# A change to a kernel

A Trainium2 kernel in Tile for eight cores. Each change is traced through the code before it is run; then its result is given, and at the end why.

## The inputs

From the reference program:

~~~python
kernel_name = 'mk_flamingo_gated_d2_seqx_r4_ef8174'
~~~

The reference program's inputs, by name, type and shape, before any split over the cores:

~~~text
x: bfloat16 [16, 112, 256]
ctx_1024: bfloat16 [16, 375, 256]
g_xattn: bfloat16 [2]
g_ffn: bfloat16 [2]
L0_xattn_ln_gamma: bfloat16 [256]
L0_xattn_ln_beta: bfloat16 [256]
L0_xattn_w_q: bfloat16 [256, 1024]
L0_xattn_w_kv: bfloat16 [256, 2048]
L0_xattn_w_out: bfloat16 [1024, 256]
L0_xattn_b_out: bfloat16 [256]
L0_xattn_gate: bfloat16 [1]
L0_ffn_w_freq_real: bfloat16 [256, 256]
L0_ffn_w_freq_imag: bfloat16 [256, 256]
L0_ffn_bias: bfloat16 [256]
L1_xattn_Wq: bfloat16 [256, 256]
L1_xattn_bq: bfloat16 [256]
L1_xattn_Wk: bfloat16 [256, 256]
L1_xattn_bk: bfloat16 [256]
L1_xattn_Wv: bfloat16 [256, 256]
L1_xattn_bv: bfloat16 [256]
L1_ffn_scale: bfloat16 [256]
L1_ffn_gate_w: bfloat16 [16, 256]
L1_ffn_gate_b: bfloat16 [16]
L1_ffn_mlp1_w: bfloat16 [16, 512, 256]
L1_ffn_mlp1_b: bfloat16 [16, 512]
L1_ffn_mlp2_w: bfloat16 [16, 256, 256]
L1_ffn_mlp2_b: bfloat16 [16, 256]
~~~

## The kernel

This version passes the check below. Lines that stand in the diff are not repeated here, as marked.

~~~python
# ... lines 1 to 13 stand in the diff
SK = 375
KC = 125
# ... lines 16 to 22 stand in the diff
    n = np.arange(D)
    ang = 2 * np.pi * ((n[:, None] * n[None, :]) % D) / D
    c, s = np.cos(ang), np.sin(ang)
    return np.stack([c, s, -s], axis=1).astype(np.float16)
def kernel(tc, ins, outs):
    nc = tc.nc
    out = outs[0]
    V, SC, PL, PE, SP = nc.vector, nc.scalar, nc.gpsimd, nc.tensor, nc.sync
    dft_d = nc.inline_tensor(_dft_constants(), name="dft_consts")
    ident_d = nc.inline_tensor(np.eye(128).astype(ml_dtypes.bfloat16), name="ident_const")
    with (
        tc.sbuf_pool(name="cst", bufs=1) as cst,
        tc.sbuf_pool(name="wk", bufs=2) as wk,
        tc.psum_pool(name="psum", bufs=5) as psp,
        tc.psum_pool(name="psc", bufs=2) as psc,
        tc.psum_pool(name="psy", bufs=1) as psy,
    ):
        def ps(shape, dt=F32):
# ... lines 41 to 48 stand in the diff
                eng.dma_start(out=t[:], in_=dram[:].rearrange("(k p) -> p k", p=128))
            return t
        def bcast(eng, name, dram, n, parts):
# ... lines 52 to 147 stand in the diff
        SP.dma_start(out=dft[:], in_=dft_d[:, :, :].rearrange("(k p) t n -> p k t n", p=128))
        SP.dma_start(out=wre[:], in_=ins["L0_ffn_w_freq_real"][:, :].rearrange("(k p) n -> p k n", p=128))
# ... lines 150 to 164 stand in the diff
        l1wqT = ct([128, 2, D], BF, "l1wqT")
# ... lines 166 to 172 stand in the diff
        for g in range(E // EG):
            t1 = ct([128, 2, EG * 512], BF, f"w1T{g}")
            SP.dma_start_transpose(out=t1[:], in_=w1d[g * EG * 512:(g + 1) * EG * 512, :])
            t2 = ct([128, 2, EG * 256], BF, f"w2T{g}")
# ... lines 177 to 182 stand in the diff
        def scaled(name, src, c):
            t = ct([S, D], F32, name)
            PL.tensor_scalar(out=t[:], in0=src[:], scalar1=c[0:S, :], scalar2=None, op0=ALU.mult)
            return t
# ... lines 187 to 203 stand in the diff
                    PE.matmul(out=p[:], lhsT=wkv[:, kk, oc * 128:(oc + 1) * 128], rhs=ctxT[:, kk, b, :],
                              start=kk == 0, stop=kk == 1)
                V.tensor_copy(out=kT[:, b, oc, :], in_=p[:])
            def vproj(i):
                hf, c = divmod(i, NC3)
                p = ps([KC, 8, 64])
                for kk in range(2):
                    PE.matmul(out=p[:], lhsT=ctxT[:, kk, b, c * KC:(c + 1) * KC],
# ... lines 212 to 223 stand in the diff
                p = ps([128, 4, 65])
                for hh in range(4):
                    h = g * 4 + hh
                    for c in range(NC3):
# ... lines 228 to 243 stand in the diff
                    for i in range(NC3):
                        vproj(pr2 * NC3 + i)
# ... lines 246 to 267 stand in the diff
        wqk = ct([128, 2, D], FH, "wqk")
        bqk = ct([128, 2], F32, "bqk")
# ... lines 270 to 279 stand in the diff
                            PE.matmul(out=p[:], lhsT=w[:, kk, oc * 128:(oc + 1) * 128], rhs=dft[:, kk, t, :],
                                      start=n == 0, stop=n == 3)
# ... lines 282 to 288 stand in the diff
                        PE.matmul(out=p[:], lhsT=a[:, kk, nk * 128:(nk + 1) * 128], rhs=dft[:, kk, t, :],
                                  start=n == 0, stop=n == 3)
# ... lines 291 to 317 stand in the diff
            for j in range(2):
                for t in range(2):
                    PE.transpose(out=p[:, 2 + j * 2 + t, :], in_=b1v[:, j, t, :], identity=ident[0:E, 0:E])
# ... lines 321 to 434 stand in the diff
            w1 = w1T[e // EG][:].rearrange("p k (e i t) -> p k e t i", e=EG, t=2)
            w2 = w2T[e // EG][:].rearrange("p k (e h) -> p k e h", e=EG)
            el = e % EG
            if nb == 1:
                p = ps([128, 2, 2, n])
                hp = [p[:, 0, :, :], p[:, 1, :, :]]
            else:
                hp = [ps([128, 2, n])[:], ps([128, 2, n])[:]]
            for t in (1, 0):
                for j in range(2):
# ... lines 445 to 468 stand in the diff
            for i, b in enumerate(bs):
                left[b] -= 1
# ... lines 471 to 512 stand in the diff
~~~

## The check

Each version is built for the chip and then run in the instruction-level simulator with its race detector on. The run must end, and the outputs must be finite and agree with the reference within bounds. A version can fail by a data race, a semaphore race, a deadlock, NaN or inf, wrong values, a read of memory that it has not written, or a refusal by the build. The simulator fills memory that was never written with NaN and refuses most reads of bytes that still belong to an earlier tile. Tile gives a tile its slot at its first write; tiles of one tag take their slots in the order in which the code first writes them, while other ready work may be reordered; a deadlock over slots is found when the kernel is built. The race detector takes semaphore waits and drains, with what follows from them, as order. Queue order serves between TensorE's matmuls and transposes, except in the row-tile case below; on another engine it does not order a compute instruction's write after an earlier compute instruction's read, whatever the distance. It also counts as data races, when nothing orders them, two engines on one PSUM bank and 32-partition quadrant, reads included; two matmuls from different row tiles of one tiling mode into one bank and quadrant; and two Pool instructions in which different Q7 cores both read or both write the same 16 partitions, the cores being counted from each operand's start partition. A wait on an engine's compute instruction covers its earlier compute instructions. Most reads of SBUF or PSUM bytes last written under another tensor's name are refused, padding included.

## Change 1, to the kernel above

~~~diff
--- before.py
+++ after.py
@@ -1,13 +1,14 @@
 import ml_dtypes
 import numpy as np
-import concourse.bass as bass
 from concourse import mybir
 CORES = ("core_a", "core_b", "hbm")
 BF = mybir.dt.bfloat16
 F32 = mybir.dt.float32
 FH = mybir.dt.float16
+I32 = mybir.dt.int32
 ALU = mybir.AluOpType
 ACT = mybir.ActivationFunctionType
+AX = mybir.AxisListType
 NB = 2
 S = 112
 D = 256
@@ -16,7 +17,13 @@
 NC3 = 3
 NH = 16
 E = 16
+EG = 4
+K = 8
 EPS = 1e-5
+EPS2 = EPS * EPS / (1.0 + EPS)
+KAPPA = (1.0 + EPS) ** -0.5
+GROUPS = [list(range(8))]
+SUM_LO, SUM_HI = 1e-25, 1e25
 def input_shard_spec():
     return {"x": (CORES, None, None), "ctx_1024": (CORES, None, None)}
 def _dft_constants():
@@ -41,8 +48,13 @@
             return psp.tile(shape, dt, name="ps", tag="ps")
         def pc(shape, dt=F32):
             return psc.tile(shape, dt, name="pc", tag="pc")
+        made = {}
         def ct(shape, dt, name):
-            return cst.tile(shape, dt, name=name)
+            if name not in made:
+                made[name] = cst.tile(shape, dt, name=name)
+            return made[name]
+        def wt(shape, dt, name, bufs=2, tag=None):
+            return wk.tile(shape, dt, name=name, bufs=bufs, tag=tag or name)
         def colvec(eng, name, dram):
             t = ct([128, 2], BF, name)
             with nc.allow_non_contiguous_dma(reason="small per-partition vector"):
@@ -52,96 +64,117 @@
             t = ct([parts, n], BF, name)
             eng.dma_start(out=t[:], in_=dram[:].unsqueeze(0).to_broadcast([parts, n]))
             return t
+        def order_after(inst, first):
+            if first is not None:
+                tc.add_manual_dep(inst.ins, first.ins.name,
+                                  mybir.DependencyInfo(mybir.DependencyClass.NoSync, mybir.DependencyReason.DATA),
+                                  reason="one activation table set at a time")
+        x = ct([S, NB, D], BF, "x")
+        SC.dma_start(out=x[:], in_=ins["x"][:, :, :].rearrange("b p d -> p b d"))
         ident = ct([128, 128], BF, "ident")
-        ctx = ct([KC, NB * NC3, D], BF, "ctx")
-        x = ct([S, NB, D], BF, "x")
+        SP.dma_start(out=ident[:], in_=ident_d[:, :])
+        ctx = [ct([KC, NC3, D], BF, f"ctx{b}") for b in range(NB)]
         wq = ct([128, 2, 1024], BF, "wq")
         wkv = ct([128, 2, 2048], BF, "wkv")
         wout = ct([128, 8, D], BF, "wout")
-        SC.dma_start(out=x[:], in_=ins["x"][:, :, :].rearrange("b p d -> p b d"))
-        SP.dma_start(out=ident[:], in_=ident_d[:, :])
-        SP.dma_start(out=ctx[:], in_=ins["ctx_1024"][:, :, :].rearrange("b (c p) d -> p (b c) d", p=KC))
+        wkv_d = ins["L0_xattn_w_kv"][:, :].rearrange("(k p) n -> p k n", p=128)
+        def load_ctx(b):
+            SP.dma_start(out=ctx[b][:], in_=ins["ctx_1024"][b, :, :].rearrange("(c p) d -> p c d", p=KC))
+        def load_wkv(lo):
+            SP.dma_start(out=wkv[:, :, lo:lo + 512], in_=wkv_d[:, :, lo:lo + 512])
+        load_ctx(0)
+        load_wkv(0)
+        SP.dma_start(out=wq[:], in_=ins["L0_xattn_w_q"][:, :].rearrange("(k p) n -> p k n", p=128))
+        load_wkv(1024)
+        load_wkv(512)
+        load_wkv(1536)
+        load_ctx(1)
         gamma = colvec(PL, "gamma", ins["L0_xattn_ln_gamma"])
         beta = colvec(PL, "beta", ins["L0_xattn_ln_beta"])
-        SC.dma_start(out=wq[:], in_=ins["L0_xattn_w_q"][:, :].rearrange("(k p) n -> p k n", p=128))
-        wkv_d = ins["L0_xattn_w_kv"][:, :].rearrange("(k p) n -> p k n", p=128)
-        SP.dma_start(out=wkv[:, :, 0:512], in_=wkv_d[:, :, 0:512])
-        SP.dma_start(out=wkv[:, :, 1024:1536], in_=wkv_d[:, :, 1024:1536])
-        SP.dma_start(out=wkv[:, :, 512:1024], in_=wkv_d[:, :, 512:1024])
-        SP.dma_start(out=wkv[:, :, 1536:2048], in_=wkv_d[:, :, 1536:2048])
-        gx = bcast(SC, "gx", ins["g_xattn"], 2, 128)
-        gf = bcast(SC, "gf", ins["g_ffn"], 2, 128)
-        gt = bcast(SC, "gt", ins["L0_xattn_gate"], 1, 128)
-        identh = ct([128, 128], FH, "identh")
-        V.tensor_copy(out=identh[:], in_=ident[:])
-        nhalf = ct([128, 2], F32, "nhalf")
+        zz = ct([128, 640], BF, "zz")
+        V.memset(zz[:], 0.0)
+        nhalf = ct([128, 1], F32, "nhalf")
         V.memset(nhalf[:], -0.5)
+        scr = ct([128, 1], F32, "scr")
+        SC.activation(out=scr[:], in_=zz[:, 0:1], func=ACT.Exp)
         qbd = ct([128, NB, 8, 2, S], FH, "qbd")
         V.memset(qbd[:], 0.0)
         v = ct([KC, NB, NC3, NH, 65], BF, "v")
         V.memset(v[:, :, :, :, 64:65], 1.0)
         v1 = ct([KC, NB, NC3, 257], BF, "v1")
         V.memset(v1[:, :, :, 256:257], 1.0)
-        th = ct([128, 5], F32, "th")
-        SC.activation(out=th[:, 0:2], in_=gx[:], func=ACT.Tanh)
-        SC.activation(out=th[:, 2:4], in_=gf[:], func=ACT.Tanh)
-        SC.activation(out=th[:, 4:5], in_=gt[:], func=ACT.Tanh)
-        def stats(src):
-            st = wk.tile([S, 6], F32, name="bnst")
+        identh = ct([128, 128], FH, "identh")
+        V.tensor_copy(out=identh[:], in_=ident[:])
+        yb = psy.tile([128, NB, D], F32, name="yb")
+        ys = [yb[0:S, b, :] for b in range(NB)]
+        def zero_matmul():
+            PE.matmul(out=yb[:], lhsT=zz[:, 0:128], rhs=zz[:, 128:640], start=True, stop=False, skip_group_check=True)
+        for _ in range(8):
+            zero_matmul()
+        def stats(src, name="bnmv"):
+            st = wt([S, 6], F32, "bnst")
             V.bn_stats(out=st[:], in_=src)
-            mv = wk.tile([S, 2], F32, name="bnmv", bufs=4)
+            mv = wt([S, 2], F32, name, bufs=4) if name == "bnmv" else ct([S, 2], F32, name)
             V.bn_aggr(out=mv[:], in_=st[:])
             return mv
-        def rsqrt(src):
-            n = src.shape[-1]
-            r = wk.tile([S, 2], F32, name="rstd", bufs=4)
-            PL.tensor_tensor(out=r[:, 0:n], in0=src, in1=nhalf[0:S, 0:n], op=ALU.pow)
+        def rsqrt(var, eps, name="rstd"):
+            r = wt([S, 1], F32, name, bufs=4) if name == "rstd" else ct([S, 1], F32, name)
+            ve = wt([S, 1], F32, "ve", bufs=4)
+            V.tensor_scalar(out=ve[:], in0=var, scalar1=eps, scalar2=None, op0=ALU.add)
+            PL.tensor_tensor(out=r[:], in0=ve[:], in1=nhalf[0:S, :], op=ALU.pow)
             return r
-        def affine(src, a, b):
-            t = wk.tile([S, 1], F32, name="veps", bufs=4)
-            V.tensor_scalar(out=t[:], in0=src, scalar1=a, scalar2=b, op0=ALU.mult, op1=ALU.add)
-            return t
-        def normalize(dst, src, mv, r):
-            V.tensor_scalar(out=dst, in0=src, scalar1=mv[:, 0:1], scalar2=r, op0=ALU.subtract, op1=ALU.mult)
-        def transpose2(src, evac):
+        def normalize(src, mv, r):
+            xn = wt([S, D], FH, "xn")
+            V.tensor_scalar(out=xn[:], in0=src, scalar1=mv[:, 0:1], scalar2=r[:], op0=ALU.subtract, op1=ALU.mult)
+            return xn
+        def transpose2(src):
             p = pc([128, 2, S], FH)
             for kk in range(2):
                 PE.transpose(out=p[:, kk, :], in_=src[:, kk * 128:(kk + 1) * 128], identity=identh[0:S, 0:S])
-            evac(p)
+            return p
         xnT = ct([128, 2, NB, S], FH, "xnT")
+        gk = ct([128, 2], F32, "gk")
+        PL.tensor_scalar(out=gk[:], in0=gamma[:], scalar1=KAPPA, scalar2=None, op0=ALU.mult)
+        xns = []
         for b in range(NB):
             mv = stats(x[:, b, :])
-            ve = affine(mv[:, 1:2], 1.0 + EPS, EPS * EPS)
-            r = rsqrt(ve[:])
-            xn = wk.tile([S, D], FH, name="xn")
-            normalize(xn[:], x[:, b, :], mv, r[:, 0:1])
-            def ev(p, b=b):
-                for kk in range(2):
-                    V.tensor_scalar(out=xnT[:, kk, b, :], in0=p[:, kk, :], scalar1=gamma[:, kk:kk + 1],
-                                    scalar2=beta[:, kk:kk + 1], op0=ALU.mult, op1=ALU.add)
-            transpose2(xn, ev)
+            xns.append(normalize(x[:, b, :], mv, rsqrt(mv[:, 1:2], EPS2)))
+        def x_transposed(b):
+            p = transpose2(xns[b])
+            V.tensor_scalar(out=xnT[:, 0, b, :], in0=p[:, 0, :], scalar1=gk[:, 0:1], scalar2=beta[:, 0:1], op0=ALU.mult, op1=ALU.add)
+            SC.activation(out=xnT[:, 1, b, :], in_=p[:, 1, :], func=ACT.Identity, scale=gk[:, 1:2], bias=beta[:, 1:2])
         ctxT = ct([128, 2, NB, SK], BF, "ctxT")
-        for b in range(NB):
+        def ctx_transposed(b):
             for kk in range(2):
-                p = ps([128, NC3, 128], BF)
+                p = pc([128, NC3, 128], BF)
                 for c in range(NC3):
-                    PE.transpose(out=p[:, c, 0:KC], in_=ctx[:, b * NC3 + c, kk * 128:(kk + 1) * 128],
-                                 identity=ident[0:KC, 0:KC])
-                cp = V.tensor_copy if kk else SC.copy
-                cp(out=ctxT[:, kk, b, :].rearrange("p (c n) -> p c n", c=NC3), in_=p[:, :, 0:KC])
-        for o2 in range(4):
-            p = ps([128, 2, NB, S])
-            for oo in range(2):
-                oc = o2 * 2 + oo
-                for kk in range(2):
-                    PE.matmul(out=p[:, oo, :, :], lhsT=wq[:, kk, oc * 128:(oc + 1) * 128], rhs=xnT[:, kk, :, :],
-                              start=kk == 0, stop=kk == 1)
-            for hf in range(2):
-                rows = slice(hf * 64, hf * 64 + 64)
-                cp = V.tensor_copy if hf else SC.copy
-                cp(out=qbd[rows, :, o2 * 2:o2 * 2 + 2, hf, :].rearrange("p b o s -> p o b s"), in_=p[rows, :, :, :])
+                    PE.transpose(out=p[:, c, 0:KC], in_=ctx[b][:, c, kk * 128:(kk + 1) * 128], identity=ident[0:KC, 0:KC])
+                SC.copy(out=ctxT[:, kk, b, :].rearrange("p (c n) -> p c n", c=NC3), in_=p[:, :, 0:KC])
+        def queries(b, pool):
+            for o2 in range(2):
+                p = pool([128, 4, S])
+                for oo in range(4):
+                    oc = o2 * 4 + oo
+                    for kk in range(2):
+                        PE.matmul(out=p[:, oo, :], lhsT=wq[:, kk, oc * 128:(oc + 1) * 128], rhs=xnT[:, kk, b, :],
+                                  start=kk == 0, stop=kk == 1)
+                for hf in range(2):
+                    rows = slice(hf * 64, hf * 64 + 64)
+                    cp = V.tensor_copy if o2 else SC.copy
+                    cp(out=qbd[rows, b, o2 * 4:o2 * 4 + 4, hf, :], in_=p[rows, :, :])
+        ctx_transposed(0)
+        x_transposed(0)
+        queries(0, pc)
+        gx = bcast(SC, "gx", ins["g_xattn"], 2, 128)
+        gf = bcast(SC, "gf", ins["g_ffn"], 2, 128)
+        gt = bcast(SC, "gt", ins["L0_xattn_gate"], 1, 128)
         SP.dma_start(out=wout[:], in_=ins["L0_xattn_w_out"][:, :].rearrange("(k p) n -> p k n", p=128))
-        bout = bcast(SP, "bout", ins["L0_xattn_b_out"], D, S)
+        bout = bcast(PL, "bout", ins["L0_xattn_b_out"], D, S)
+        fbias = bcast(PL, "fbias", ins["L0_ffn_bias"], D, S)
+        bq = colvec(PL, "bq", ins["L1_xattn_bq"])
+        bv = bcast(PL, "bv", ins["L1_xattn_bv"], D, S)
+        rsc = colvec(PL, "rsc", ins["L1_ffn_scale"])
+        gbias = bcast(PL, "gbias", ins["L1_ffn_gate_b"], E, S)
         dft = ct([128, 2, 3, D], FH, "dft")
         wre = ct([128, 2, D], BF, "wre")
         wim = ct([128, 2, D], BF, "wim")
@@ -150,15 +183,10 @@
         SP.dma_start(out=wim[:], in_=ins["L0_ffn_w_freq_imag"][:, :].rearrange("(k p) n -> p k n", p=128))
         l1wv = ct([128, 2, D], BF, "l1wv")
         SP.dma_start(out=l1wv[:], in_=ins["L1_xattn_Wv"][:, :].rearrange("(k p) n -> p k n", p=128))
-        fbias = bcast(PL, "fbias", ins["L0_ffn_bias"], D, S)
-        bq = colvec(PL, "bq", ins["L1_xattn_bq"])
-        bv = bcast(PL, "bv", ins["L1_xattn_bv"], D, S)
-        rsc = colvec(SP, "rsc", ins["L1_ffn_scale"])
         gw = ct([E, D], BF, "gw")
         SP.dma_start(out=gw[:], in_=ins["L1_ffn_gate_w"][:, :])
         b1 = ct([E, 512], BF, "b1")
         SP.dma_start(out=b1[:], in_=ins["L1_ffn_mlp1_b"][:, :])
-        gbias = bcast(SP, "gbias", ins["L1_ffn_gate_b"], E, S)
         b2 = ct([128, D], BF, "b2")
         V.memset(b2[:], 0.0)
         SP.dma_start(out=b2[0:E, :], in_=ins["L1_ffn_mlp2_b"][:, :])
@@ -166,7 +194,6 @@
         SP.dma_start_transpose(out=l1wqT[:], in_=ins["L1_xattn_Wq"][:, :])
         l1wkT = ct([128, 2, D], BF, "l1wkT")
         SP.dma_start_transpose(out=l1wkT[:], in_=ins["L1_xattn_Wk"][:, :])
-        EG = 4
         w1T, w2T = [], []
         w1d = ins["L1_ffn_mlp1_w"][:, :, :].rearrange("e i h -> (e i) h")
         w2d = ins["L1_ffn_mlp2_w"][:, :, :].rearrange("e h i -> (e h) i")
@@ -177,6 +204,10 @@
             SP.dma_start_transpose(out=t2[:], in_=w2d[g * EG * 256:(g + 1) * EG * 256, :])
             w1T.append(t1)
             w2T.append(t2)
+        th = ct([128, 5], F32, "th")
+        SC.activation(out=th[:, 0:2], in_=gx[:], func=ACT.Tanh)
+        SC.activation(out=th[:, 2:4], in_=gf[:], func=ACT.Tanh)
+        SC.activation(out=th[:, 4:5], in_=gt[:], func=ACT.Tanh)
         c0 = ct([128, 1], F32, "c0")
         PL.tensor_tensor(out=c0[:], in0=th[:, 0:1], in1=th[:, 4:5], op=ALU.mult)
         c1, c2, c3 = th[:, 2:3], th[:, 1:2], th[:, 3:4]
@@ -187,17 +218,38 @@
         bout_s = scaled("bout_s", bout, c0)
         xb0 = []
         for b in range(NB):
-            t = ct([S, D], F32, f"xb0_{b}")
+            t = ct([S, D], FH, f"xb0_{b}")
             PL.tensor_tensor(out=t[:], in0=x[:, b, :], in1=bout_s[:], op=ALU.add)
             xb0.append(t)
         fb_s = scaled("fb_s", fbias, c1)
         bv_s = scaled("bv_s", bv, c2)
+        rk = ct([128, 2], F32, "rk")
+        PL.tensor_scalar(out=rk[:], in0=rsc[:], scalar1=KAPPA, scalar2=None, op0=ALU.mult)
+        cth = ct([128, 1], F32, "cth")
+        V.memset(cth[:], 0.851 * 7.0)
+        ones = ct([128, 128], BF, "ones")
+        V.memset(ones[:], 1.0)
+        rts = [ct([S, 128], BF, f"rt{b}") for b in range(NB)]
+        for b in range(NB):
+            V.memset(rts[b][:], 0.0)
+        top4 = ct([S, 8], F32, "top4")
+        V.memset(top4[:], 3.2e38)
+        rcall = ct([S, NB, 17], F32, "rcall")
         kT = ct([128, NB, 8, SK], FH, "kT")
-        x1s, x1fs = [None] * NB, [None] * NB
-        def attention(b):
-            pT = wk.tile([KC, 8 * NC3 * 2 * S + 16], BF, name="pT", tag=f"pT{b}", bufs=1)
+        x1p = [None] * NB
+        def negated_max_rows(mx, n):
+            mxb = wt([S, 128], BF, "mxb", bufs=1)
+            V.memset(mxb[:], 0.0)
+            V.tensor_copy(out=mxb[:, 0:n], in_=mx)
+            p = ps([128, S], BF)
+            PE.transpose(out=p[:], in_=mxb[:], identity=ident[0:S, 0:S])
+            t = wt([16, S], BF, "mxT", bufs=1)
+            V.tensor_scalar(out=t[:], in0=p[0:16, :], scalar1=-1.0, scalar2=None, op0=ALU.mult)
+            return t
+        def attention(b, safe=False):
+            pT = wt([KC, 8 * NC3 * 2 * S + 16], BF, "pT", bufs=1, tag=f"pT{b}")
             V.memset(pT[:, 8 * NC3 * 2 * S:], 0.0)
-            att = wk.tile([S, NH, 64], FH, name="att")
+            att = wt([S, NH, 64], FH, "att")
             def kproj(oc):
                 p = ps([128, SK])
                 for kk in range(2):
@@ -212,12 +264,27 @@
                               rhs=wkv[:, kk, 1024 + hf * 512:1024 + (hf + 1) * 512], start=kk == 0, stop=kk == 1)
                 cp = V.tensor_copy if i % 2 else SC.copy
                 cp(out=v[:, b, c, hf * 8:hf * 8 + 8, 0:64], in_=p[:])
+            shift = None
+            def shifts():
+                mx = wt([S, NH], F32, "mx", bufs=1)
+                for h in range(NH):
+                    p = ps([S, SK])
+                    PE.matmul(out=p[:], lhsT=qbd[:, b, h // 2, h % 2, :], rhs=kT[:, b, h // 2, :], start=True, stop=True)
+                    V.reduce_max(out=mx[:, h:h + 1], in_=p[:], axis=AX.X)
+                neg = negated_max_rows(mx[:], NH)
+                t = wt([16, NH, S], BF, "shift", bufs=1)
+                for h in range(NH):
+                    V.tensor_scalar(out=t[:, h, :], in0=neg[:], scalar1=ident[0:16, h:h + 1], scalar2=None, op0=ALU.mult)
+                return t
             def scores(u):
                 p = ps([KC, 2, 2 * S])
                 for t in range(2):
                     pr, c = divmod(u * 2 + t, NC3)
                     PE.matmul(out=p[:, t, :], lhsT=kT[:, b, pr, c * KC:(c + 1) * KC], rhs=qbd[:, b, pr, :, :],
-                              start=True, stop=True)
+                              start=True, stop=not safe)
+                    if safe:
+                        PE.matmul(out=p[:, t, :], lhsT=ones[0:16, 0:KC], rhs=shift[:, pr * 2:pr * 2 + 2, :],
+                                  start=False, stop=True)
                 SC.activation(out=pT[:, u * 4 * S:(u + 1) * 4 * S], in_=p[:].rearrange("p a s -> p (a s)"),
                               func=ACT.Exp, scale=0.125)
             def values(g):
@@ -228,16 +295,21 @@
                         off = ((h // 2) * NC3 + c) * 2 * S + (h % 2) * S
                         PE.matmul(out=p[:, hh, :], lhsT=pT[:, off:off + 128], rhs=v[:, b, c, h, :],
                                   start=c == 0, stop=c == 2)
-                rc = wk.tile([S, 4], F32, name="rc")
-                V.reciprocal(out=rc[:], in_=p[0:S, :, 64])
+                rc = rcall[:, b, g * 4:g * 4 + 4]
+                V.reciprocal(out=rc, in_=p[0:S, :, 64])
                 V.tensor_tensor(out=att[:, g * 4:g * 4 + 4, :], in0=p[0:S, :, 0:64],
-                                in1=rc[:].unsqueeze(2).to_broadcast([S, 4, 64]), op=ALU.mult)
-            kproj(0)
-            kproj(1)
+                                in1=rc.unsqueeze(2).to_broadcast([S, 4, 64]), op=ALU.mult)
+            if safe:
+                for oc in range(8):
+                    kproj(oc)
+                shift = shifts()
+            else:
+                kproj(0)
+                kproj(1)
             for pr2 in range(4):
                 for u in range(pr2 * 3, pr2 * 3 + 3):
                     scores(u)
-                if pr2 < 3:
+                if pr2 < 3 and not safe:
                     kproj(2 * pr2 + 2)
                     kproj(2 * pr2 + 3)
                 if pr2 < 2:
@@ -246,22 +318,19 @@
                 if pr2:
                     values(pr2 - 1)
             values(3)
-            attT = wk.tile([128, 8, S], FH, name="attT")
+            attT = wt([128, 8, S], FH, "attT")
             af = att[:].rearrange("p h d -> p (h d)")
             for q in range(2):
                 p = ps([128, 4, S], FH)
                 for j in range(4):
                     jj = q * 4 + j
                     PE.transpose(out=p[:, j, :], in_=af[:, jj * 128:(jj + 1) * 128], identity=identh[0:S, 0:S])
-                V.tensor_copy(out=attT[:, q * 4:q * 4 + 4, :], in_=p[:])
-            p = ps([S, D])
+                V.tensor_scalar(out=attT[:, q * 4:q * 4 + 4, :], in0=p[:], scalar1=c0[:], scalar2=None, op0=ALU.mult)
+            p = ps([128, D])
+            PE.matmul(out=p[:], lhsT=identh[0:S, :], rhs=xb0[b][:], start=True, stop=False)
             for j in range(8):
-                PE.matmul(out=p[:], lhsT=attT[:, j, :], rhs=wout[:, j, :], start=j == 0, stop=j == 7)
-            x1 = ct([S, D], F32, f"x1_{b}")
-            V.scalar_tensor_tensor(out=x1[:], in0=p[:], scalar=c0[0:S, :], in1=xb0[b][:], op0=ALU.mult, op1=ALU.add)
-            x1f = ct([S, D], F32, f"x1f_{b}")
-            PL.tensor_tensor(out=x1f[:], in0=x1[:], in1=fb_s[:], op=ALU.add)
-            x1s[b], x1fs[b] = x1, x1f
+                PE.matmul(out=p[0:S, :], lhsT=attT[:, j, :], rhs=wout[:, j, :], start=False, stop=j == 7)
+            x1p[b] = p
         arT = ct([128, 2, D], FH, "arT")
         aiT = ct([128, 2, D], FH, "aiT")
         mm = ct([128, 2, D], FH, "mm")
@@ -270,10 +339,13 @@
         gwT = ct([128, 2, E], BF, "gwT")
         b1T = ct([128, 4, E], F32, "b1T")
         b1m = ct([128, 4, E], F32, "b1m")
+        b1n = ct([128, 4, E], F32, "b1n")
         def spectral_matrix():
+            V.memset(wre[0:1, 0, :], 0.0)
+            V.memset(wim[0:1, 0, :], 0.0)
             for oc in range(2):
                 for dst, t0, t1 in ((arT, (wre, 0), (wim, 1)), (aiT, (wim, 0), (wre, 2))):
-                    p = ps([128, D])
+                    p = pc([128, D])
                     n = 0
                     for w, t in (t0, t1):
                         for kk in range(2):
@@ -282,7 +354,7 @@
                             n += 1
                     SC.copy(out=dst[:, oc, :], in_=p[:])
             for nk in range(2):
-                p = ps([128, D])
+                p = pc([128, D])
                 n = 0
                 for a, t in ((arT, 0), (aiT, 2)):
                     for kk in range(2):
@@ -291,27 +363,27 @@
                         n += 1
                 SC.mul(out=mm[:, nk, :], in_=p[:], mul=1.0 / D)
         def score_matrix():
-            p = ps([128, 2, D])
+            p = pc([128, 2, D])
             for oc in range(2):
                 for kk in range(2):
                     PE.matmul(out=p[:, oc, :], lhsT=l1wqT[:, kk, oc * 128:(oc + 1) * 128], rhs=l1wkT[:, kk, :],
                               start=kk == 0, stop=kk == 1)
             SC.copy(out=wqk[:], in_=p[:])
-            p = ps([128, 2])
+            p = pc([128, 2])
             for oc in range(2):
                 for kk in range(2):
                     PE.matmul(out=p[:, oc:oc + 1], lhsT=l1wkT[:, kk, oc * 128:(oc + 1) * 128], rhs=bq[:, kk:kk + 1],
                               start=kk == 0, stop=kk == 1)
             V.tensor_copy(out=bqk[:], in_=p[:])
-        def keys_values(b):
+        def values1(b):
             for c in range(NC3):
-                p = ps([KC, D])
+                p = pc([KC, D])
                 for kk in range(2):
                     PE.matmul(out=p[:], lhsT=ctxT[:, kk, b, c * KC:(c + 1) * KC], rhs=l1wv[:, kk, :],
                               start=kk == 0, stop=kk == 1)
-                SC.copy(out=v1[:, b, c, 0:256], in_=p[:])
+                SC.activation(out=v1[:, b, c, 0:256], in_=p[:], func=ACT.Copy, scale=c2[0:KC, :])
         def small_transposes():
-            p = ps([128, 6, E], BF)
+            p = pc([128, 6, E], BF)
             for kk in range(2):
                 PE.transpose(out=p[:, kk, :], in_=gw[:, kk * 128:(kk + 1) * 128], identity=ident[0:E, 0:E])
             b1v = b1[:].rearrange("e (j i t) -> e j t i", j=2, t=2)
@@ -321,114 +393,106 @@
             V.tensor_copy(out=gwT[:], in_=p[:, 0:2, :])
             V.tensor_copy(out=b1T[:], in_=p[:, 2:6, :])
             V.tensor_scalar(out=b1m[:], in0=p[:, 2:6, :], scalar1=-7.0, scalar2=None, op0=ALU.add)
+            V.tensor_scalar(out=b1n[:], in0=p[:, 2:6, :], scalar1=-1.0, scalar2=7.0, op0=ALU.mult, op1=ALU.add)
         tT = ct([128, 2, NB, S], FH, "tT")
-        rT = ct([128, NB, S], BF, "rT")
         gbc = ct([128, NB, E, S], BF, "gbc")
-        xrs = [None] * NB
+        x3s, mv3, c3rs = [None] * NB, [None] * NB, [None] * NB
         last_exp = [None] * NB
-        last_pool = [None]
-        def chain(b):
-            mv = stats(x1s[b][:])
-            ve = affine(mv[:, 1:2], 1.0, EPS)
-            r = rsqrt(ve[:])
-            xn = wk.tile([S, D], FH, name="xn")
-            normalize(xn[:], x1s[b][:], mv, r[:, 0:1])
-            nT = wk.tile([128, 2, S], FH, name="nT")
-            transpose2(xn, lambda p: V.tensor_copy(out=nT[:], in_=p[:]))
+        def chain(b, safe=False):
+            mv = stats(x1p[b][0:S, :])
+            r = rsqrt(mv[:, 1:2], EPS)
+            rc1 = wt([S, 1], F32, "rc1")
+            PL.tensor_tensor(out=rc1[:], in0=r[:], in1=c1[0:S, :], op=ALU.mult)
+            x1h = wt([S, D], FH, "x1h")
+            SC.copy(out=x1h[:], in_=x1p[b][0:S, :])
+            x1f = wt([S, D], F32, "x1f")
+            PL.tensor_tensor(out=x1f[:], in0=x1h[:], in1=fb_s[:], op=ALU.add)
+            nT = wt([128, 2, S], FH, "nT")
+            V.tensor_copy(out=nT[:], in_=transpose2(x1h)[:])
             p = pc([S, D])
             for kk in range(2):
                 PE.matmul(out=p[:], lhsT=nT[:, kk, :], rhs=mm[:, kk, :], start=kk == 0, stop=kk == 1)
-            x2 = ct([S, D], F32, f"x2_{b}")
-            V.scalar_tensor_tensor(out=x2[:], in0=p[:], scalar=c1[0:S, :], in1=x1fs[b][:], op0=ALU.mult, op1=ALU.add)
-            x2v = ct([S, D], F32, f"x2v_{b}")
+            x2 = wt([S, D], F32, "x2")
+            V.scalar_tensor_tensor(out=x2[:], in0=p[:], scalar=rc1[:], in1=x1f[:], op0=ALU.mult, op1=ALU.add)
+            mv = stats(x2[:])
+            r = rsqrt(mv[:, 1:2], EPS)
+            xn = normalize(x2[:], mv, r)
+            x2v = wt([S, D], F32, "x2v")
             PL.tensor_tensor(out=x2v[:], in0=x2[:], in1=bv_s[:], op=ALU.add)
-            mv = stats(x2[:])
-            ve = affine(mv[:, 1:2], 1.0, EPS)
-            r = rsqrt(ve[:])
-            xn = wk.tile([S, D], FH, name="xn")
-            normalize(xn[:], x2[:], mv, r[:, 0:1])
-            nT = wk.tile([128, 2, S], FH, name="nT")
-            transpose2(xn, lambda p: V.tensor_copy(out=nT[:], in_=p[:]))
-            q1T = wk.tile([128, 2, S], FH, name="q1T")
+            nT = wt([128, 2, S], FH, "nT")
+            V.tensor_copy(out=nT[:], in_=transpose2(xn)[:])
+            q1T = wt([128, 2, S], FH, "q1T")
             p = pc([128, 2, S])
             for oc in range(2):
                 for kk in range(2):
                     PE.matmul(out=p[:, oc, :], lhsT=wqk[:, kk, oc * 128:(oc + 1) * 128], rhs=nT[:, kk, :],
                               start=kk == 0, stop=kk == 1)
-            for oc in range(2):
-                V.tensor_scalar(out=q1T[:, oc, :], in0=p[:, oc, :], scalar1=bqk[:, oc:oc + 1], scalar2=None, op0=ALU.add)
+            V.tensor_scalar(out=q1T[:, 0, :], in0=p[:, 0, :], scalar1=bqk[:, 0:1], scalar2=None, op0=ALU.add)
+            SC.activation(out=q1T[:, 1, :], in_=p[:, 1, :], func=ACT.Identity, bias=bqk[:, 1:2])
+            neg = None
+            if safe:
+                p = ps([S, SK])
+                for kk in range(2):
+                    PE.matmul(out=p[:], lhsT=q1T[:, kk, :], rhs=ctxT[:, kk, b, :], start=kk == 0, stop=kk == 1)
+                mx = wt([S, 1], F32, "mx1", bufs=1)
+                V.reduce_max(out=mx[:], in_=p[:], axis=AX.X)
+                neg = negated_max_rows(mx[:], 1)
             p = pc([KC, NC3, S])
             for c in range(NC3):
                 for kk in range(2):
                     PE.matmul(out=p[:, c, :], lhsT=ctxT[:, kk, b, c * KC:(c + 1) * KC], rhs=q1T[:, kk, :],
-                              start=kk == 0, stop=kk == 1)
-            p1 = wk.tile([KC, NC3, S], BF, name="p1")
-            last_exp[b] = SC.activation(out=p1[:], in_=p[:], func=ACT.Exp, scale=1.0 / 16.0)
+                              start=kk == 0, stop=kk == 1 and not safe)
+                if safe:
+                    PE.matmul(out=p[:, c, :], lhsT=ones[0:16, 0:KC], rhs=neg[:], start=False, stop=True)
+            p1 = wt([KC, NC3, S], BF, "p1")
+            SC.activation(out=p1[:], in_=p[:], func=ACT.Exp, scale=1.0 / 16.0)
             p = pc([S, 257])
             for c in range(NC3):
                 PE.matmul(out=p[:], lhsT=p1[:, c, :], rhs=v1[:, b, c, :], start=c == 0, stop=c == 2)
-            rc = wk.tile([S, 1], F32, name="rc1")
-            V.reciprocal(out=rc[:], in_=p[:, 256:257])
-            rc2 = wk.tile([S, 1], F32, name="rc2")
-            V.tensor_tensor(out=rc2[:], in0=rc[:], in1=c2[0:S, :], op=ALU.mult)
+            V.reciprocal(out=rcall[:, b, 16:17], in_=p[:, 256:257])
             x3 = ct([S, D], F32, f"x3_{b}")
-            V.scalar_tensor_tensor(out=x3[:], in0=p[:, 0:256], scalar=rc2[:], in1=x2v[:], op0=ALU.mult, op1=ALU.add)
-            mv = stats(x3[:])
-            ve2 = wk.tile([S, 2], F32, name="ve2")
-            V.tensor_scalar(out=ve2[:, 0:1], in0=mv[:, 1:2], scalar1=1.0 + EPS, scalar2=EPS * EPS, op0=ALU.mult, op1=ALU.add)
-            V.tensor_scalar(out=ve2[:, 1:2], in0=mv[:, 1:2], scalar1=1.0, scalar2=EPS, op0=ALU.mult, op1=ALU.add)
-            r = rsqrt(ve2[:])
-            xn = wk.tile([S, D], FH, name="xn")
-            normalize(xn[:], x3[:], mv, r[:, 0:1])
-            def ev(p):
-                for kk in range(2):
-                    V.tensor_scalar(out=tT[:, kk, b, :], in0=p[:, kk, :], scalar1=rsc[:, kk:kk + 1], scalar2=None, op0=ALU.mult)
-            transpose2(xn, ev)
+            V.scalar_tensor_tensor(out=x3[:], in0=p[:, 0:256], scalar=rcall[:, b, 16:17], in1=x2v[:], op0=ALU.mult, op1=ALU.add)
+            mv = stats(x3[:], f"mv3_{b}")
+            xn = normalize(x3[:], mv, rsqrt(mv[:, 1:2], EPS2))
+            p = transpose2(xn)
+            V.tensor_scalar(out=tT[:, 0, b, :], in0=p[:, 0, :], scalar1=rk[:, 0:1], scalar2=None, op0=ALU.mult)
+            SC.activation(out=tT[:, 1, b, :], in_=p[:, 1, :], func=ACT.Copy, scale=rk[:, 1:2])
             p = pc([S, E])
             for kk in range(2):
                 PE.matmul(out=p[:], lhsT=tT[:, kk, b, :], rhs=gwT[:, kk, :], start=kk == 0, stop=kk == 1)
-            g = wk.tile([S, E], F32, name="glog")
+            g = wt([S, E], F32, "glog")
             V.tensor_tensor(out=g[:], in0=p[:], in1=gbias[:], op=ALU.add)
-            m8 = wk.tile([S, 8], F32, name="m8")
+            m8 = wt([S, 8], F32, "m8")
             V.max(out=m8[:], in_=g[:])
-            gm = wk.tile([S, E], F32, name="gm")
+            gm = wt([S, E], F32, "gm")
             V.tensor_scalar(out=gm[:], in0=g[:], scalar1=m8[:, 0:1], scalar2=None, op0=ALU.subtract)
-            ge = wk.tile([S, E], F32, name="ge")
-            V.tensor_scalar(out=ge[:], in0=g[:], scalar1=m8[:, 3:4], scalar2=None, op0=ALU.is_ge)
-            ex = wk.tile([S, E], F32, name="ex")
+            ex = wt([S, E], F32, "ex")
             last_exp[b] = SC.activation(out=ex[:], in_=gm[:], func=ACT.Exp)
-            exm = wk.tile([S, E], F32, name="exm")
-            sm = wk.tile([S, 1], F32, name="sm")
-            V.scalar_tensor_tensor(out=exm[:], in0=ex[:], scalar=1.0, in1=ge[:], op0=ALU.mult, op1=ALU.mult, accum_out=sm[:])
-            rs = wk.tile([S, 1], F32, name="rs")
-            V.reciprocal(out=rs[:], in_=sm[:])
-            rt = wk.tile([S, 128], BF, name="rt")
-            V.memset(rt[:, E:], 0.0)
-            V.tensor_scalar(out=rt[:, 0:E], in0=exm[:], scalar1=rs[:], scalar2=None, op0=ALU.mult)
-            p = pc([128, S], BF)
-            PE.transpose(out=p[:], in_=rt[:], identity=ident[0:S, 0:S])
-            V.tensor_copy(out=rT[:, b, :], in_=p[:])
+            V.tensor_copy(out=top4[:, 0:4], in_=m8[:, 0:4])
+            mr = wt([S, E], F32, "mr")
+            V.match_replace(out=mr[:], in_to_replace=top4[:], in_values=g[:], imm_value=-3e38)
+            rt = rts[b]
+            sm = wt([S, 1], F32, "sm")
+            V.scalar_tensor_tensor(out=rt[:, 0:E], in0=mr[:], scalar=-1e38, in1=ex[:], op0=ALU.is_lt, op1=ALU.mult, accum_out=sm[:])
             for e4 in range(E // 4):
                 p = pc([128, 4, S])
                 for t in range(4):
                     e = e4 * 4 + t
-                    PE.matmul(out=p[:, t, :], lhsT=ident[:, e:e + 1].to_broadcast([128, 128]), rhs=rT[:, b, :], start=True, stop=True)
+                    PE.matmul(out=p[:, t, :], lhsT=rt[:, e:e + 1].to_broadcast([S, 128]), rhs=ident[0:S, 0:S], start=True, stop=True)
                 SC.mul(out=gbc[:, b, e4 * 4:e4 * 4 + 4, :], in_=p[:], mul=1.0 / 1.702)
-            n3 = wk.tile([S, D], F32, name="n3")
-            PL.tensor_scalar(out=n3[:], in0=x3[:], scalar1=mv[:, 0:1], scalar2=r[:, 1:2], op0=ALU.subtract, op1=ALU.mult)
-            n3c = wk.tile([S, D], F32, name="n3c")
-            PL.tensor_scalar(out=n3c[:], in0=n3[:], scalar1=c3[0:S, :], scalar2=None, op0=ALU.mult)
-            xr = ct([S, D], F32, f"xr_{b}")
-            PL.tensor_tensor(out=xr[:], in0=n3c[:], in1=x3[:], op=ALU.add)
-            xrs[b] = xr
-        yb = psy.tile([S, NB, D], F32, name="yb")
-        ys = [yb[:, b, :] for b in range(NB)]
+            rs = wt([S, 1], F32, "rs")
+            V.reciprocal(out=rs[:], in_=sm[:])
+            c3rs[b] = ct([S, 1], F32, f"c3rs{b}")
+            PL.tensor_tensor(out=c3rs[b][:], in0=rs[:], in1=c3[0:S, :], op=ALU.mult)
+            x3s[b], mv3[b] = x3, mv
+            rT = wt([128, S], BF, "rT")
+            p = pc([128, S], BF)
+            PE.transpose(out=p[:], in_=rt[:], identity=ident[0:S, 0:S])
+            V.tensor_copy(out=rT[:], in_=p[:])
+            PE.matmul(out=ys[b], lhsT=rT[:], rhs=b2[:], start=False, stop=False, skip_group_check=True)
         left = [E] * NB
-        def order_after(inst, first):
-            tc.add_manual_dep(inst.ins, first.ins.name,
-                              mybir.DependencyInfo(mybir.DependencyClass.NoSync, mybir.DependencyReason.DATA),
-                              reason="one activation table set at a time")
-        def expert(e, bs, silu):
+        last_pool = [None]
+        def expert(e, bs, silu, on_act=False, after=None):
             nb = len(bs)
             b0 = bs[0]
             n = nb * S
@@ -445,24 +509,32 @@
                     for kk in range(2):
                         PE.matmul(out=hp[t][:, j, :], lhsT=w1[:, kk, el, t, j * 128:(j + 1) * 128],
                                   rhs=tT[:, kk, b0:b0 + nb, :], start=kk == 0, stop=kk == 1)
-            def wt(nm):
-                return wk.tile([128, 2, n], BF, name=nm, bufs=3)[:]
-            gl, li, sg, l1, s1, s2 = wt("gl"), wt("li"), wt("sg"), wt("l1"), wt("s1"), wt("s2")
+            def et(nm, bufs=3):
+                return wt([128, 2, n], BF, nm, bufs=bufs)[:]
+            gl, li, sg, l1, s1, s2 = et("gl"), et("li"), et("sg"), et("l1"), et("s1"), et("s2")
             for j in range(2):
                 SC.activation(out=li[:, j, :], in_=hp[1][:, j, :], func=ACT.Relu, bias=b1m[:, j * 2 + 1, e:e + 1])
             V.tensor_scalar(out=l1, in0=li, scalar1=0.0, scalar2=8.0, op0=ALU.min, op1=ALU.add)
             gb = gbc[:, b0:b0 + nb, e, :].unsqueeze(1).to_broadcast([128, 2, nb, S])
-            last_pool[0] = PL.tensor_tensor(out=s1.rearrange("p j (b s) -> p j b s", b=nb), in0=l1.rearrange("p j (b s) -> p j b s", b=nb),
-                             in1=gb, op=ALU.mult)
-            for j in range(2):
-                V.tensor_scalar(out=gl[:, j, :], in0=hp[0][:, j, :], scalar1=b1T[:, j * 2, e:e + 1], scalar2=7.0,
-                                op0=ALU.add, op1=ALU.min)
+            last_pool[0] = PL.tensor_tensor(out=s1.rearrange("p j (b s) -> p j b s", b=nb),
+                                            in0=l1.rearrange("p j (b s) -> p j b s", b=nb), in1=gb, op=ALU.mult)
+            if on_act:
+                rg = et("rg", 2)
+                for j in range(2):
+                    SC.activation(out=rg[:, j, :], in_=hp[0][:, j, :], func=ACT.Relu, scale=-1.0, bias=b1n[:, j * 2, e:e + 1])
+                V.tensor_scalar(out=gl, in0=rg, scalar1=-1.0, scalar2=7.0, op0=ALU.mult, op1=ALU.add)
+            else:
+                for j in range(2):
+                    V.tensor_scalar(out=gl[:, j, :], in0=hp[0][:, j, :], scalar1=b1T[:, j * 2, e:e + 1], scalar2=7.0,
+                                    op0=ALU.add, op1=ALU.min)
             if silu:
-                a = SC.activation(out=sg, in_=gl, func=ACT.Silu, scale=1.702)
-                order_after(a, last_exp[NB - 1])
+                order_after(SC.activation(out=sg, in_=gl, func=ACT.Silu, scale=1.702), after)
             else:
-                th1, u = wt("th1"), wt("u")
-                SC.activation(out=th1, in_=gl, func=ACT.Tanh, scale=0.851)
+                th1, u = et("th1", 2), et("u", 2)
+                if on_act:
+                    SC.activation(out=th1, in_=rg, func=ACT.Tanh, scale=-0.851, bias=cth[:])
+                else:
+                    SC.activation(out=th1, in_=gl, func=ACT.Tanh, scale=0.851)
                 V.tensor_scalar(out=u, in0=th1, scalar1=0.851, scalar2=0.851, op0=ALU.mult, op1=ALU.add)
                 V.tensor_tensor(out=sg, in0=u, in1=gl, op=ALU.mult)
             V.tensor_tensor(out=s2, in0=sg, in1=s1, op=ALU.mult)
@@ -471,42 +543,60 @@
                 for j in range(2):
                     PE.matmul(out=ys[b], lhsT=s2[:, j, i * S:(i + 1) * S], rhs=w2[:, j, el, :],
                               start=False, stop=(left[b] == 0 and j == 1), skip_group_check=True)
-        GROUPS = [list(range(8))]
-        res = [ct([S, D], BF, f"res{b}") for b in range(NB)]
-        every = [wk.tile([S, 8, D], BF, name=f"every{b}", tag=f"pT{b}", bufs=1) for b in range(NB)]
-        def start_y(b):
-            PE.matmul(out=ys[b], lhsT=rT[:, b, :], rhs=b2[:], start=False, stop=False, skip_group_check=True)
-        def finish(b):
-            V.scalar_tensor_tensor(out=res[b][:], in0=ys[b], scalar=c3[0:S, :], in1=xrs[b][:], op0=ALU.mult, op1=ALU.add)
-        zz = ct([1, 640], BF, "zz")
-        V.memset(zz[:], 0.0)
-        PE.matmul(out=yb[:], lhsT=zz[:, 0:S], rhs=zz[:, 128:640], start=True, stop=False, skip_group_check=True)
+        RW = D + 2
+        res = [ct([S, RW], BF, f"res{b}") for b in range(NB)]
+        every = [wt([S, 8, RW], BF, f"every{b}", bufs=1, tag=f"pT{b}") for b in range(NB)]
+        def residual(b):
+            r = rsqrt(mv3[b][:, 1:2], EPS, f"r3_{b}")
+            n3 = wt([S, D], F32, "n3", bufs=1)
+            PL.tensor_scalar(out=n3[:], in0=x3s[b][:], scalar1=mv3[b][:, 0:1], scalar2=r[:], op0=ALU.subtract, op1=ALU.mult)
+            n3c = wt([S, D], F32, "n3c", bufs=1)
+            PL.tensor_scalar(out=n3c[:], in0=n3[:], scalar1=c3[0:S, :], scalar2=None, op0=ALU.mult)
+            xr = ct([S, D], F32, f"xr_{b}")
+            PL.tensor_tensor(out=xr[:], in0=n3c[:], in1=x3s[b][:], op=ALU.add)
+            return xr
+        def finish(b, xr):
+            V.scalar_tensor_tensor(out=res[b][:, 0:D], in0=ys[b], scalar=c3rs[b][:], in1=xr[:], op0=ALU.mult, op1=ALU.add)
+        def count_safe():
+            a = wt([S, NB, 17], F32, "cs_a", bufs=1)
+            V.tensor_scalar(out=a[:], in0=rcall[:], scalar1=1.0 / SUM_HI, scalar2=None, op0=ALU.is_ge)
+            a2 = wt([S, NB, 17], F32, "cs_b", bufs=1)
+            cnt = wt([S, 1], F32, "cs_n", bufs=1)
+            V.scalar_tensor_tensor(out=a2[:], in0=rcall[:], scalar=1.0 / SUM_LO, in1=a[:], op0=ALU.is_le, op1=ALU.mult, accum_out=cnt[:])
+            for b in range(NB):
+                V.tensor_copy(out=res[b][:, D:RW], in_=cnt[:].to_broadcast([S, 2]))
+        def send(cc, b):
+            return cc.remote_dma_broadcast_einops(every[b][:], res[b][:], remote_sem=cc.sems[b], repeat="R p f -> S p R f")
+        def store(b):
+            SP.dma_start(out=out[:, :, :].rearrange("(r b) p d -> b p r d", b=NB)[b], in_=every[b][:, :, 0:D])
         attention(0)
+        ctx_transposed(1)
+        x_transposed(1)
+        queries(1, pc)
         spectral_matrix()
         score_matrix()
-        keys_values(0)
         small_transposes()
+        values1(0)
         chain(0)
         attention(1)
-        keys_values(1)
+        values1(1)
         chain(1)
-        K = 8
-        start_y(0)
-        start_y(1)
+        count_safe()
         for e in range(K):
-            expert(e, [0], False)
+            expert(e, [0], False, on_act=e % 2 == 0)
+        xr0 = residual(0)
         tc.hold_ready_signals(GROUPS, last_pool[0].ins)
         with tc.collective(replica_groups=GROUPS, shared_outs=[t[:] for t in every], sems=NB) as cc:
-            incs = []
             for e in range(K, E):
-                expert(e, [0, 1], True)
-            finish(0)
-            incs.append(cc.remote_dma_broadcast_einops(every[0][:], res[0][:], remote_sem=cc.sems[0], repeat="R p f -> S p R f"))
+                expert(e, [0, 1], True, after=last_exp[1])
+            finish(0, xr0)
+            n0 = send(cc, 0)
+            xr1 = residual(1)
             for e in range(K):
-                expert(e, [1], True)
-            finish(1)
-            incs.append(cc.remote_dma_broadcast_einops(every[1][:], res[1][:], remote_sem=cc.sems[1], repeat="R p f -> S p R f"))
-            for b in range(NB):
-                cc.wait_inc(cc.sems[b], incs[b], acquire=[every[b][:]])
+                expert(e, [1], True, after=last_exp[1])
+            finish(1, xr1)
+            n1 = send(cc, 1)
+            cc.wait_inc(cc.sems[0], n0, acquire=[every[0][:]])
+            cc.wait_inc(cc.sems[1], n1, acquire=[every[1][:]])
         for b in range(NB):
-            SP.dma_start(out=out[:, :, :].rearrange("(r b) p d -> b p r d", b=NB)[b], in_=every[b][:])
+            store(b)
~~~

### Trace

1. The hunks in order, without judgement.
 - Header: `import concourse.bass` goes; `EG`, `K`, `EPS2`, `KAPPA`, `GROUPS`, `SUM_LO/HI` arrive.
 - `ct` memoises by name; `wt` wraps `wk`; `order_after` moves up.
 - Loads: `ctx` becomes two tiles, `wkv` is still loaded in quarters, and small broadcasts move to the Pool queue.
 - `yb` becomes [128, NB, D], zeroed by eight `zero_matmul()` calls.
 - Layer norms: `EPS2`, with `gk` and `rk` carrying `KAPPA`.
 - `queries`, `ctx_transposed` and `x_transposed` run per batch through `pc`.
 - `attention`: the residual enters through `identh`, and the PSUM tile is kept in `x1p[b]`.
 - `spectral_matrix`: row 0 of `wre` and `wim` is cleared; `values1` scales by `c2`.
 - `chain`: gate through `match_replace`, unnormalised `rt`, and `c3rs`.
 - `expert`: an `on_act` branch. The tail: rows of `RW = 258`, `count_safe`, `residual`.

2. PSUM space. The pools hold 5 + 2 + 1 = 8 banks. `yb` is 2*256*4 = 2048 bytes, one bank. The largest `pc` tile, [128, 2, D] F32, is also 2048 bytes; `pc([128, 4, S])` is 1792. All fit.

3. Can the zeroing of `yb` be lost? `PE.matmul(out=yb[:], ..., start=True, ...)` runs eight times before anything else in that bank. On each trip bits are cleared and set over all four quadrants and 512 columns, with zeros written. Every later write to `ys[b]` has `start=False`, so the bias matmul and then 16 experts by two halves add up. No other tile shares the bank while `yb` lives, and the matmuls stay in queue order. The sum stands.

4. Can `x1p[b]` starve the `ps` slots? It holds one of five. After `attention(0)`, the spectral, score and value helpers use `pc`, and `chain(0)` last reads `x1p[0]` at `SC.copy(out=x1h[:], in_=x1p[b][0:S, :])`. `attention(1)` follows and keeps one slot until `chain(1)`. The experts come afterwards. No circular wait appears. The residual matmul has K = 112, M = 128 and `start=True`; the eight others write rows 0 to 111 with `start=False`.

5. Does the first chain lose its mean subtraction? It transposes raw `x1h` and applies `rc1 = r*c1` later. In `spectral_matrix` the contraction index of `w` is its row, multiplied by `dft[p, n]`, so row 0 is the constant frequency. Clearing it with `V.memset(wre[0:1, 0, :], 0.0)` and `V.memset(wim[0:1, 0, :], 0.0)` removes the mean's part in exact arithmetic. The algebra agrees.

6. Double norm: var(1+EPS) + EPS² equals (1+EPS)(var + EPS²/(1+EPS)). `KAPPA` therefore belongs on the scale. `gk = gamma*KAPPA`, beta unscaled and `rk = rsc*KAPPA` are right in value.

7. Gate: `top4[:, 4:8]` holds 3.2e38, which matches no logit; the four maxima become -3e38, and `is_lt -1e38` gives the mask. `sm` is the F32 sum, and `c3rs = c3/sm` normalises `ys[b]` in `finish`. The bias matmul uses the same unnormalised `rT`. For `rt[:, e:e + 1].to_broadcast([S, 128])` against `ident[0:S, 0:S]`, K is 112 on both sides. The pad columns of `rt` are zeroed by `V.memset(rts[b][:], 0.0)`, so `rT` rows 16 to 127 are defined.

8. `on_act`, for e = 0, 2, 4, 6: `rg = relu(7 - b1 - h)` and `gl = 7 - rg = min(h + b1, 7)`. The tanh argument, -0.851*rg + 0.851*7, is 0.851*gl. Odd e takes the old branch. Values agree.

9. Bytes before reads. `rcall` is filled in columns 0 to 15 by `values` and column 16 by `chain`, for both batches, before `count_safe`. `res[b]` columns 256 and 257 come from `count_safe`, 0 to 255 from `finish`, both before `send`. `every` at 8*258*2 = 4128 bytes fits the 10784-byte `pT` slot of its batch. The last `values` read is 5264 + 128 = 5392, the end of `pT`. Nothing is unwritten.

10. Order in the tail: `order_after(..., after)` gets `last_exp[1]`, set by `chain(1)`. `wait_inc` precedes both stores and names both `every` tiles. Pool operands all start at partition 0. No unordered pair is visible. The `safe` branches never run, since both calls leave `safe=False`.

11. Operand legality of the new scalars. In `normalize`, `mv[:, 0:1]` and `r[:]` are both F32. In `x_transposed`: `V.tensor_scalar(out=xnT[:, 0, b, :], in0=p[:, 0, :], scalar1=gk[:, 0:1], scalar2=beta[:, 0:1], ...)`. Here `gk = ct([128, 2], F32, "gk")`, while `beta` comes from `colvec`, which has `t = ct([128, 2], BF, name)`. One pointer scalar is fp32 and the other bf16.

12. Is that pair allowed? The removed line used `gamma` and `beta`, both BF. The Trainium skill, in "DVE: scalar operands, raw-bit mode, write accounting and state across instructions", states that the Vector engine has a single dtype register for both pointer scalars, so they must share a dtype; its VectorE page repeats the rule. No cast of `beta` is printed, and both batches issue the instruction. The neighbouring `SC.activation` mixes F32 `scale` with BF `bias`; for ScalarE the skill does not say.

13. Weighing. Arithmetic, slots, first writes and order close. The one open fault is certain on every schedule: the mixed-dtype scalar pair in `x_transposed`, met at build ahead of any simulated result. The doubt is whether the builder enforces the pairing or accepts it, in which case the values would be right. The forecast is a refusal by the build.

Verdict before the run: the build refuses it (chance of passing: 42 in 100).

### Result

The version was refused by the build.

~~~text
AssertionError: Scalar1 (dt.float32) and Scalar2 (dt.bfloat16) are both pointer scalars; the engine reads both at one dtype (imm_dtype) — match their dtypes or pass one as a literal.
~~~

## Trying a fix

Step 11 found this fault: in `x_transposed`, Scalar1 (dt.float32) is `gk[:, 0:1]` and Scalar2 (dt.bfloat16) is `beta[:, 0:1]`. A repair has to supply `beta` as F32. Rounding `gk` to BF would lose `KAPPA`, so `beta` is copied. The neighbouring `SC.activation` gets the same copy.

~~~diff
--- before.py
+++ after.py
@@ -134,4 +134,6 @@
             return p
         xnT = ct([128, 2, NB, S], FH, "xnT")
+        betaf = ct([128, 2], F32, "betaf")
+        V.tensor_copy(out=betaf[:], in_=beta[:])
         gk = ct([128, 2], F32, "gk")
         PL.tensor_scalar(out=gk[:], in0=gamma[:], scalar1=KAPPA, scalar2=None, op0=ALU.mult)
@@ -142,6 +144,6 @@
         def x_transposed(b):
             p = transpose2(xns[b])
-            V.tensor_scalar(out=xnT[:, 0, b, :], in0=p[:, 0, :], scalar1=gk[:, 0:1], scalar2=beta[:, 0:1], op0=ALU.mult, op1=ALU.add)
-            SC.activation(out=xnT[:, 1, b, :], in_=p[:, 1, :], func=ACT.Identity, scale=gk[:, 1:2], bias=beta[:, 1:2])
+            V.tensor_scalar(out=xnT[:, 0, b, :], in0=p[:, 0, :], scalar1=gk[:, 0:1], scalar2=betaf[:, 0:1], op0=ALU.mult, op1=ALU.add)
+            SC.activation(out=xnT[:, 1, b, :], in_=p[:, 1, :], func=ACT.Identity, scale=gk[:, 1:2], bias=betaf[:, 1:2])
         ctxT = ct([128, 2, NB, SK], BF, "ctxT")
         def ctx_transposed(b):
~~~

Both pointer scalars become F32, and the copy from bf16 is exact, so the values stay. The other printed two-pointer instructions, in `normalize` and `residual`, already take F32 pairs. The new tile holds 8 bytes per partition before padding and has its own slot, so no slot wait arises. The refusal came at the first such instruction, so a later fault may still be hidden; a pass is the likelier result. Chance of passing: 80 in 100.

The patched version passed the check.

The pass confirms that equal F32 pointer scalars cure the refusal and that no second fault lay behind it in the check; the patched version was not run on a chip. The new tile and copy give up nothing of the change; the copy waits for the load of `beta`, and the two readers wait for the copy. The hunk on `SC.activation` was not tested alone, so its need is not proven. Casting `beta` on the Pool engine beside `gk` would also serve. Nor does a repair have to supply `beta` as F32, as the text before the run says: a multiply by `gk` and an add of `beta` in two instructions, each with one pointer scalar, would meet the rule too.

## Why change 1 failed

The deciding rule stands in the Trainium skill's page on DVE scalar operands: the engine has one dtype register for both pointer scalars, so the two have to share a dtype. Before the change the instruction took `gamma` and `beta`, both made by `colvec` in bfloat16. Folding `KAPPA` into a new tile changed one of the two.

On a chip. The build refuses this version, so no program exists and nothing reaches a chip.

The trace in hindsight. The forecast was right. Steps 11 and 12 decided it, and both hold. Recounted: the pools take 5 + 2 + 1 = 8 banks, `every` needs 8*258*2 = 4128 bytes, and the last `values` read ends at 5264 + 128 = 5392, the width of `pT`. The result settles the doubt in step 13: the builder does enforce the pairing. The patched version, which differs only in the `betaf` lines, passed, which agrees with the closings in steps 3 to 10.

To carry over. When a constant is folded into one per-partition scalar of a two-scalar Vector instruction, compare the dtypes of both pointer scalars again, following each back to the tile that made it.
